# A change to a kernel

A Trainium2 kernel in raw Bass. Each change is traced through the code before it is run; then its result is given, and at the end why.

## The inputs

The reference program's inputs, by name, type and shape:

~~~text
L0_attn_x: float32 [16, 256, 128]
L0_attn_w_qkv: float32 [128, 384]
L0_attn_w_out: float32 [128, 128]
L0_attn_b_out: float32 [128]
L0_attn_proj: float32 [16, 8, 32]
L0_ffn_router_w: float32 [8, 128]
L0_ffn_router_b: float32 [8]
L0_ffn_temperature: float32 [1]
L0_ffn_wg: float32 [8, 128, 256]
L0_ffn_wp: float32 [8, 128, 256]
L0_ffn_wo: float32 [8, 256, 128]
~~~

## The kernel

This version passes the check below.

~~~python
from contextlib import ExitStack
import concourse.bass as bass
from concourse import mybir
F32 = mybir.dt.float32
I32 = mybir.dt.int32
ALU = mybir.AluOpType
ACT = mybir.ActivationFunctionType
AX_X = mybir.AxisListType.X
P = 128
LN_EPS = 1e-5
DEN_EPS = 1e-6
GATE_EPS = 1e-8
SINKHORN_ITERS = 3
EXP_LN_TABLE = "natural_log_exp_and_others"
def build_program(nc, x, wqT, wkT, wv, w_out, b_out, proj, router_wT, router_b, temperature, w_expert, out):
    D = wv.shape[0]
    NT = x.shape[1] // D
    NB = NT // 2
    HEADS, F = 16, proj.shape[1]
    HD = D // HEADS
    E = router_wT.shape[1]
    FF = w_expert.shape[2] // 3
    FC = FF // P
    FEAT = HEADS * F
    CH = FEAT // P
    HC = HEADS // CH
    VC = HC * HD
    AUG = VC + HC
    TOPK = 2
    ST = 256
    SLOT_TILES = (NT * P * TOPK - E) // ST + E
    GROUP = 4
    NG = NT // GROUP
    RING = 8
    ROUTED = 2
    LINKS = 8
    EARLY = 8
    slots_x = nc.dram_tensor("slots_x", [SLOT_TILES * ST, D], F32, kind="Internal").ap()
    slots_y = nc.dram_tensor("slots_y", [SLOT_TILES * ST, D], F32, kind="Internal").ap()
    with ExitStack() as ctx:
        def sb(name, shape, dt=F32):
            return ctx.enter_context(nc.sbuf_tensor(name, shape, dt))
        def sem(name):
            return ctx.enter_context(nc.semaphore(name))
        ident = sb("ident", [P, P])
        ones = sb("ones", [P, P])
        earlier = sb("earlier", [P, P])
        head_of_row = sb("head_of_row", [P, HEADS])
        chunk_mask = sb("chunk_mask", [P, AUG])
        rank_of_expert = sb("rank_of_expert", [P, E])
        tile_number = sb("tile_number", [P, SLOT_TILES, E])
        scan_keep = sb("scan_keep", [P, E, NT])
        eps_tile = sb("eps_tile", [P, 1])
        zeros = sb("zeros", [P, 2 * D])
        acc = sb("acc", [P, NT, D])
        xn = sb("xn", [P, NT, D])
        xnT = sb("xnT", [P, NT * P])
        wqT_sb, wkT_sb, wv_sb, w_out_sb = (sb(n, [P, D]) for n in ("wqT_sb", "wkT_sb", "wv_sb", "w_out_sb"))
        b_out_sb = sb("b_out_sb", [P, D])
        proj_sb = sb("proj_sb", [P, F])
        proj_diag = sb("proj_diag", [P, HEADS, F])
        w_feat = sb("w_feat", [P, 2, FEAT])
        router_sb = sb("router_sb", [P, E])
        router_b_sb = sb("router_b_sb", [P, E])
        temp_sb = sb("temp_sb", [P, 1])
        temp_lim = sb("temp_lim", [P, 1])
        inv_temp = sb("inv_temp", [P, 1])
        stats = sb("stats", [P, NT, 6])
        moments = sb("moments", [P, NT, 2])
        std = sb("std", [P, NT])
        rstd = sb("rstd", [P, NT])
        xT_stage = [sb(f"xT_stage{i}", [P, 2 * P]) for i in range(2)]
        v_aug = [sb(f"v_aug{i}", [P, 2, CH, AUG]) for i in range(2)]
        neg_max = [sb(f"neg_max{n}", [P, HEADS]) for n in range(4)]
        z_sb = [sb(f"z_sb{n}", [P, FEAT]) for n in range(4)]
        feat = [[sb(f"feat{i}_{n}", [P, FEAT]) for n in range(4)] for i in range(2)]
        kv_sb = [sb(f"kv_sb{i}", [P, CH, AUG]) for i in range(2)]
        qT_sb = [sb(f"qT_sb{h}", [P, CH * P]) for h in range(2)]
        den = sb("den", [P, 2 * CH, HC])
        inv_den = sb("inv_den", [P, 2 * CH, HC])
        att = sb("att", [P, 2 * P])
        attT = sb("attT", [P, 2 * P])
        W = NT * E
        scores = sb("scores", [P, W])
        row_max, row_sum, row_ln = (sb(n, [P, NT]) for n in ("row_max", "row_sum", "row_ln"))
        row_shift, row_exp, row_log = (sb(n, [P, W]) for n in ("row_shift", "row_exp", "row_log"))
        col_negmax, col_sum, col_ln = (sb(n, [P, 1]) for n in ("col_negmax", "col_sum", "col_ln"))
        col_exp, col_log = (sb(n, [P, 2 * P]) for n in ("col_exp", "col_log"))
        gate_exp, gates, rest = (sb(n, [P, W]) for n in ("gate_exp", "gates", "rest"))
        gate_sum, gate_inv, best_rank = (sb(n, [P, NT]) for n in ("gate_sum", "gate_inv", "best_rank"))
        top = [sb(f"top{k}", [P, NT]) for k in range(TOPK)]
        chosen = [sb(f"chosen{k}", [P, W]) for k in range(TOPK)]
        is_best, ranked, mask = (sb(n, [P, W]) for n in ("is_best", "ranked", "mask"))
        top_sum, top_inv = sb("top_sum", [P, NT]), sb("top_inv", [P, NT])
        weight = [sb(f"weight{k}", [P, NT]) for k in range(TOPK)]
        totals, prefix, start = (sb(n, [P, E, NT]) for n in ("totals", "prefix", "start"))
        position, picked = sb("position", [P, W]), [sb(f"picked{k}", [P, W]) for k in range(TOPK)]
        padded_i, tiles_i = sb("padded_i", [P, E], I32), sb("tiles_i", [P, E], I32)
        tiles_f, tiles_end, first_slot = (sb(n, [P, E]) for n in ("tiles_f", "tiles_end", "first_slot"))
        slot_f = [sb(f"slot_f{k}", [P, NT]) for k in range(TOPK)]
        slot_i = [sb(f"slot_i{k}", [P, NT], I32) for k in range(TOPK)]
        past = sb("past", [P, SLOT_TILES, E])
        expert_f = sb("expert_f", [P, SLOT_TILES])
        expert_i = sb("expert_i", [P, SLOT_TILES], I32)
        w_up = [sb(f"w_up{i}", [P, 2 * FF]) for i in range(2)]
        w_down = [sb(f"w_down{i}", [P, FF]) for i in range(2)]
        x_tile = [sb(f"x_tile{i}", [P, 2, D]) for i in range(2)]
        xT_tile = [sb(f"xT_tile{i}", [P, ST]) for i in range(2)]
        gate_act = [sb(f"gate_act{i}", [P, FC * ST]) for i in range(2)]
        hidden = [sb(f"hidden{i}", [P, FC, ST]) for i in range(2)]
        y_tile = [sb(f"y_tile{i}", [P, 2, D]) for i in range(2)]
        y_back = sb("y_back", [P, RING, TOPK, D])
        bank = [ctx.enter_context(nc.psum_tensor(f"bank{i}", [P, 512], F32)) for i in range(8)]
        V_BANK, Z_BANK, QT_BANK, KV_BANK, ROUTE_BANK = 0, 1, 5, 6, 7
        ND = CH * AUG
        x_landed = [sem(f"x_landed{g}") for g in range(NG)]
        weights_landed, zeros_landed = sem("weights_landed"), sem("zeros_landed")
        zeros_set, consts_set, ident_set, chunk_mask_set = (
            sem(n) for n in ("zeros_set", "consts_set", "ident_set", "chunk_mask_set"))
        stats_done, moments_done, std_done, rstd_done, xn_ready = (
            sem(n) for n in ("stats_done", "moments_done", "std_done", "rstd_done", "xn_ready"))
        xnT_ready, xnT_copied, scores_ready, base_added = (
            sem(n) for n in ("xnT_ready", "xnT_copied", "scores_ready", "base_added"))
        diag_ready, w_feat_ready, w_feat_copied = sem("diag_ready"), sem("w_feat_ready"), sem("w_feat_copied")
        xT_staged = [sem(f"xT_staged{i}") for i in range(2)]
        z_ready, z_negmax, z_shifted, feat_ready = (
            sem(n) for n in ("z_ready", "z_negmax", "z_shifted", "feat_ready"))
        v_ready, v_copied, kv_ready, kv_masked = (sem(n) for n in ("v_ready", "v_copied", "kv_ready", "kv_masked"))
        qT_ready, qT_copied, nd_ready, den_step, att_ready = (
            sem(n) for n in ("qT_ready", "qT_copied", "nd_ready", "den_step", "att_ready"))
        attT_ready, attT_copied, proj_ready, acc_added = (
            sem(n) for n in ("attT_ready", "attT_copied", "proj_ready", "acc_added"))
        route_step = sem("route_step")
        row_shifted, row_exped, row_summed, row_lned, row_normed = (
            sem(n) for n in ("row_shifted", "row_exped", "row_summed", "row_lned", "row_normed"))
        cols_in, col_maxed, col_summed, col_lned, col_normed, rows_in = (
            sem(n) for n in ("cols_in", "col_maxed", "col_summed", "col_lned", "col_normed", "rows_in"))
        gates_exped, mask_ready, counts_ready, slots_ready, experts_ready = (
            sem(n) for n in ("gates_exped", "mask_ready", "counts_ready", "slots_ready", "experts_ready"))
        scattered = sem("scattered")
        w_up_landed = [sem(f"w_up_landed{i}") for i in range(2)]
        w_down_landed = [sem(f"w_down_landed{i}") for i in range(2)]
        rows_landed = [sem(f"rows_landed{i}") for i in range(2)]
        y_stored = [sem(f"y_stored{i}") for i in range(2)]
        xT_ready, xT_copied, up_ready, relu_done, hidden_ready, y_ready, y_copied = (
            sem(n) for n in ("xT_ready", "xT_copied", "up_ready", "relu_done", "hidden_ready", "y_ready", "y_copied"))
        gathered = [sem(f"gathered{i}") for i in range(RING)]
        first_added, combined, out_stored = sem("first_added"), sem("combined"), sem("out_stored")
        N_WEIGHTS = 9
        def routing_tile(j):
            return (j % 2) * NB + j // 2
        def by_tile(t):
            return t[:, :].rearrange("p (i e) -> p i e", e=E)
        def wide(t, n):
            return t[:, :].unsqueeze(2).broadcast_to([P, t.shape[1], n])
        def over_tiles(t, n):
            return t[:, :].unsqueeze(1).broadcast_to([P, n, t.shape[1]])
        def late(v, n):
            return not isinstance(v, int) or v >= n
        def attend_early(engine, step):
            step(-1, -1, 1, back=False, tail=False, route=True)
            step(0, 0, 0, tail=False, route=True)
            for b in range(1, ROUTED):
                step(b, b // 2, b % 2, route=True)
            with engine.Fori(ROUTED // 2, EARLY // 2 - 1) as i:
                step(2 * i, i, 0)
                step(2 * i + 1, i, 1)
            step(EARLY - 2, EARLY // 2 - 1, 0)
            step(EARLY - 1, EARLY // 2 - 1, 1, front=False)
            step(EARLY, EARLY // 2, 0, front=False, back=False)
        def attend_late(step):
            for b in range(EARLY - 1, NB + 1):
                step(b, b // 2, b % 2, front=b + 1 < NB, back=EARLY <= b < NB, tail=b > EARLY)
        def experts(engine, step):
            step(0, 0, 0)
            step(1, 0, 1)
            with engine.Fori(1, SLOT_TILES // 2 - 2) as i:
                step(2 * i, i, 0)
                step(2 * i + 1, i, 1)
            for k in range(SLOT_TILES // 2 * 2 - 4, SLOT_TILES):
                step(k, k // 2, k % 2)
        block = ctx.enter_context(nc.Block())
        @block.sync
        def _(sp):
            for g in range(NG):
                cols = slice(g * GROUP * D, (g + 1) * GROUP * D)
                sp.dma_start(acc[:, g * GROUP:(g + 1) * GROUP, :].rearrange("p j d -> p (j d)"),
                             x[:, cols]).then_inc(x_landed[g], 16)
            sp.wait_ge(zeros_set, 1)
            ZR = ST * SLOT_TILES // P
            for r in range(0, ZR, 2):
                rows = slots_x.rearrange("(p r) d -> p (r d)", p=P)
                sp.dma_start(rows[:, r * D:(r + 2) * D], zeros[:, :]).then_inc(zeros_landed, 16)
            def stage(f_half, par):
                f = 2 * f_half + par
                sp.wait_ge(z_ready, 4 * (f - 1))
                sp.wait_ge(v_ready, f - 1)
                src = xnT[:, bass.ds(f * (2 * P), 2 * P)]
                sp.dma_start(xT_stage[par][:, :], src).then_inc(xT_staged[par], 16)
            sp.wait_ge(xnT_copied, NG)
            with sp.Fori(ROUTED // 2, EARLY // 2 - 1) as i:
                stage(i, 1)
                stage(i + 1, 0)
            expert_reg = sp.alloc_register("expert_reg")
            ys = slots_y.rearrange("(k t p) d -> k p t d", t=2, p=P)
            xs = slots_x.rearrange("(k t p) d -> k p t d", t=2, p=P)
            def load_rows(k, par):
                if late(k, 2):
                    sp.wait_ge(xT_ready, k - 1)
                sp.dma_start(x_tile[par][:, :, :],
                             xs[bass.ds(k, 1), :, :, :].rearrange("a p t d -> (a p) t d"))\
                    .then_inc(rows_landed[par], 16)
            def expert_of(k):
                sp.reg_load(expert_reg, expert_i[0:1, bass.ds(k, 1)])
                return bass.ds(sp.snap(expert_reg, min_val=0, max_val=E - 1), 1)
            def load_up(k, par):
                e = expert_of(k)
                if late(k, 2):
                    sp.wait_ge(up_ready, 2 * k - 2)
                sp.dma_start(w_up[par][:, :], w_expert[e, :, 0:2 * FF].rearrange("a p n -> (a p) n"))\
                    .then_inc(w_up_landed[par], 16)
            def load_down(k, par):
                e = expert_of(k)
                if late(k, 2):
                    sp.wait_ge(y_ready, k - 1)
                sp.dma_start(w_down[par][:, :], w_expert[e, :, 2 * FF:3 * FF].rearrange("a p n -> (a p) n"))\
                    .then_inc(w_down_landed[par], 16)
            def store_tile(k, par):
                sp.wait_ge(y_copied, k + 1)
                sp.dma_start(ys[bass.ds(k, 1), :, :, :].rearrange("a p t d -> (a p) t d"),
                             y_tile[par][:, :, :]).then_inc(y_stored[par], 16)
            def expert_step(k, k_half, par):
                if not isinstance(k, int) or k + 4 < SLOT_TILES:
                    load_rows(k + 4, par)
                if not isinstance(k, int) or k + 3 < SLOT_TILES:
                    load_up(k + 3, 1 - par)
                if not isinstance(k, int) or k + 2 < SLOT_TILES:
                    load_down(k + 2, par)
                store_tile(k, par)
            sp.wait_ge(experts_ready, 1)
            load_up(0, 0)
            load_up(1, 1)
            load_down(0, 0)
            load_down(1, 1)
            sp.wait_ge(scattered, 16 * NT * TOPK)
            for k in range(4):
                load_rows(k, k % 2)
            load_up(2, 0)
            experts(sp, expert_step)
            for g in range(NG):
                sp.wait_ge(combined, GROUP * (g + 1))
                cols = slice(g * GROUP * D, (g + 1) * GROUP * D)
                sp.dma_start(out[:, cols], acc[:, g * GROUP:(g + 1) * GROUP, :].rearrange("p j d -> p (j d)"))\
                    .then_inc(out_stored, 16)
            sp.wait_ge(out_stored, 16 * NG)
        @block.gpsimd
        def _(pool):
            pool.memset(zeros[:, :], 0.0).then_inc(zeros_set, 1)
            pool.memset(ident[:, :], 0.0).then_inc(zeros_set, 1)
            pool.memset(eps_tile[:, :], LN_EPS).then_inc(consts_set, 1)
            pool.memset(ones[:, :], 1.0).then_inc(consts_set, 1)
            pool.memset(head_of_row[:, :], 1.0).then_inc(zeros_set, 1)
            pool.memset(earlier[:, :], 1.0).then_inc(zeros_set, 1)
            pool.memset(scan_keep[:, :, :], 1.0).then_inc(zeros_set, 1)
            for i in range(2):
                pool.memset(v_aug[i][:, :, :, VC:AUG], 1.0).then_inc(consts_set, 1)
            pool.wait_ge(zeros_set, 5)
            pool.affine_select(out=ident[:, :], in_=ident[:, :], compare_op=ALU.not_equal, fill=1.0, base=0,
                               pattern=[[-1, P]], channel_multiplier=1).then_inc(ident_set, 1)
            pool.affine_select(out=head_of_row[:, :], in_=head_of_row[:, :], compare_op=ALU.is_ge, fill=0.0, base=0,
                               pattern=[[-HD, HEADS]], channel_multiplier=1).then_inc(zeros_set, 1)
            pool.affine_select(out=earlier[:, :], in_=earlier[:, :], compare_op=ALU.is_ge, fill=0.0, base=-1,
                               pattern=[[1, P]], channel_multiplier=-1).then_inc(consts_set, 1)
            pool.wait_ge(zeros_set, 6)
            pool.affine_select(out=head_of_row[:, :], in_=head_of_row[:, :], compare_op=ALU.is_ge, fill=0.0,
                               base=HD - 1, pattern=[[HD, HEADS]], channel_multiplier=-1).then_inc(ident_set, 1)
            pool.memset(scan_keep[:, :, 0:1], 0.0).then_inc(consts_set, 1)
            pool.iota(rank_of_expert[:, :], pattern=[[-1, E]], base=E, channel_multiplier=0,
                      allow_small_or_imprecise_dtypes=True).then_inc(consts_set, 1)
            pool.iota(tile_number[:, :, :], pattern=[[1, SLOT_TILES], [0, E]], base=0, channel_multiplier=0,
                      allow_small_or_imprecise_dtypes=True).then_inc(consts_set, 1)
            pool.wait_ge(weights_landed, 16 * N_WEIGHTS)
            for g in range(NG):
                tiles = acc[:, g * GROUP:(g + 1) * GROUP, :]
                pool.wait_ge(xn_ready, g + 1)
                pool.tensor_tensor(tiles, tiles, xn[:, g * GROUP:(g + 1) * GROUP, :], ALU.add)\
                    .then_inc(base_added, 1)
                pool.wait_ge(base_added, 2 * g + 1)
                pool.tensor_tensor(tiles, tiles, over_tiles(b_out_sb, GROUP), ALU.add).then_inc(base_added, 1)
            pool.wait_ge(slots_ready, TOPK)
            pool.wait_ge(zeros_landed, 16 * (ST * SLOT_TILES // P // 2))
            for j in range(NT):
                i = routing_tile(j)
                for k in range(TOPK):
                    pool.indirect_dma_start(slots_x, bass.IndirectOffsetOnAxis(slot_i[k][:, i:i + 1], 0),
                                            xn[:, j, :], None).then_inc(scattered, 16)
            pool.wait_ge(y_stored[0], 16 * ((SLOT_TILES + 1) // 2))
            pool.wait_ge(y_stored[1], 16 * (SLOT_TILES // 2))
            for j in range(NT):
                i = routing_tile(j)
                if j >= RING:
                    pool.wait_ge(combined, j - RING + 1)
                for k in range(TOPK):
                    pool.indirect_dma_start(y_back[:, j % RING, k, :], None, slots_y,
                                            bass.IndirectOffsetOnAxis(slot_i[k][:, i:i + 1], 0))\
                        .then_inc(gathered[j % RING], 16)
            for r in range(RING):
                pool.wait_ge(gathered[r], 16 * TOPK * (NT // RING))
        CONSTS = 8
        @block.tensor
        def _(pe):
            pe.wait_ge(weights_landed, 16 * N_WEIGHTS)
            pe.wait_ge(diag_ready, 1)
            diag = proj_diag[:, :, :].rearrange("p h f -> p (h f)")
            pe.matmul(bank[2][:, :], wkT_sb[:, :], diag, start=True, stop=True).then_inc(w_feat_ready, 1)
            pe.matmul(bank[3][:, :], wqT_sb[:, :], diag, start=True, stop=True).then_inc(w_feat_ready, 1)
            def transposes(g):
                if g >= 2:
                    pe.wait_ge(xnT_copied, g - 1)
                pe.wait_ge(xn_ready, g + 1)
                for t in range(GROUP):
                    mm = pe.transpose(bank[g % 2][:, t * P:(t + 1) * P], xn[:, g * GROUP + t, :], ident[:, :])
                mm.then_inc(xnT_ready, 1)
            def router(g):
                pe.wait_ge(xnT_copied, g + 1)
                for t in range(GROUP):
                    j = g * GROUP + t
                    i = routing_tile(j)
                    mm = pe.matmul(bank[ROUTE_BANK][:, i * E:(i + 1) * E], xnT[:, j * P:(j + 1) * P],
                                   router_sb[:, :], start=True, stop=True)
                mm.then_inc(scores_ready, 1)
            pe.wait_ge(ident_set, 1)
            for g in range(NG + 1):
                if g < NG:
                    transposes(g)
                if g >= 1:
                    router(g - 1)
            def xT(f, par, half):
                if isinstance(f, int):
                    return xnT[:, (2 * f + half) * P:(2 * f + half + 1) * P]
                return xT_stage[par][:, half * P:(half + 1) * P]
            def z(n, f, f_half, par):
                if n == 0 and not isinstance(f, int):
                    pe.wait_ge(xT_staged[par], 16 * (f_half + par - ROUTED // 2))
                if late(f, 1):
                    pe.wait_ge(z_shifted, 4 * f + n - 3)
                pe.matmul(bank[Z_BANK + n][:, :], xT(f, par, n % 2),
                          w_feat[:, n // 2, :], start=True, stop=True).then_inc(z_ready, 1)
            def v(f, par):
                if late(f, 1):
                    pe.wait_ge(v_copied, f)
                for h in range(2):
                    mm = pe.matmul(bank[V_BANK][:, h * P:(h + 1) * P], xT(f, par, h),
                                   wv_sb[:, :], start=True, stop=True)
                mm.then_inc(v_ready, 1)
            def kv(b, par):
                pe.wait_ge(feat_ready, 4 * b + 2)
                pe.wait_ge(v_copied, b + 1)
                if late(b, 1):
                    pe.wait_ge(att_ready, b)
                if isinstance(b, int) and b == EARLY:
                    pe.wait_ge(y_copied, SLOT_TILES)
                for c in range(CH):
                    for h in range(2):
                        mm = pe.matmul(bank[KV_BANK][:, c * AUG:(c + 1) * AUG], feat[par][h][:, c * P:(c + 1) * P],
                                       v_aug[par][:, h, c, :], start=(h == 0), stop=(h == 1))
                mm.then_inc(kv_ready, 1)
            def qT(h, b, par):
                pe.wait_ge(feat_ready, 4 * b + 3 + h)
                if h == 1:
                    pe.wait_ge(qT_copied, 2 * b + 1)
                elif late(b, 2):
                    pe.wait_ge(acc_added, b - 1)
                for c in range(CH):
                    mm = pe.transpose(bank[QT_BANK][:, c * P:(c + 1) * P],
                                      feat[par][2 + h][:, c * P:(c + 1) * P], ident[:, :])
                mm.then_inc(qT_ready, 1)
            def numden(b, par):
                pe.wait_ge(qT_copied, 2 * b + 2)
                pe.wait_ge(kv_masked, b + 1)
                for h in range(2):
                    for c in range(CH):
                        at = ND + (h * CH + c) * AUG
                        mm = pe.matmul(bank[KV_BANK][:, at:at + AUG], qT_sb[h][:, c * P:(c + 1) * P],
                                       kv_sb[par][:, c, :], start=True, stop=True)
                mm.then_inc(nd_ready, 1)
            def attention_T(b):
                pe.wait_ge(att_ready, b + 1)
                for h in range(2):
                    mm = pe.transpose(bank[V_BANK][:, (2 + h) * P:(3 + h) * P], att[:, h * P:(h + 1) * P],
                                      ident[:, :])
                mm.then_inc(attT_ready, 1)
            def project(b, last):
                pe.wait_ge(attT_copied, b + 1)
                if not last:
                    pe.wait_ge(qT_copied, 2 * b + 4)
                for h in range(2):
                    mm = pe.matmul(bank[QT_BANK][:, h * P:(h + 1) * P], attT[:, h * P:(h + 1) * P],
                                   w_out_sb[:, :], start=True, stop=True)
                mm.then_inc(proj_ready, 1)
            def route_link(n):
                part = n % 5
                if n >= 5 * SINKHORN_ITERS:
                    if n == 5 * SINKHORN_ITERS + 1:
                        pe.wait_ge(mask_ready, 1)
                        pe.matmul(bank[ROUTE_BANK][:, 0:W], earlier[:, :], mask[:, :], start=True, stop=True)
                        pe.matmul(bank[ROUTE_BANK][:, W:2 * W], ones[:, :], mask[:, :], start=True, stop=True)\
                            .then_inc(counts_ready, 1)
                elif part == 2:
                    pe.wait_ge(row_normed, n // 5 + 1)
                    for h in range(2):
                        mm = pe.transpose(bank[ROUTE_BANK][:, h * P:(h + 1) * P], row_log[:, h * P:(h + 1) * P],
                                          ident[:, :])
                    mm.then_inc(cols_in, 1)
                elif part == 4:
                    pe.wait_ge(col_normed, n // 5 + 1)
                    for h in range(2):
                        mm = pe.transpose(bank[ROUTE_BANK][:, W + h * P:W + (h + 1) * P],
                                          col_log[:, h * P:(h + 1) * P], ident[:, :])
                    mm.then_inc(rows_in, 1)
            def step(b, b_half, par, front=True, back=True, tail=True, route=False):
                f, f_half, f_par = b + 1, b_half + par, 1 - par
                link = LINKS * f if route else None
                if front:
                    z(0, f, f_half, f_par)
                if route and link >= 1:
                    route_link(link - 1)
                if front:
                    z(1, f, f_half, f_par)
                if route:
                    for n in range(3):
                        route_link(link + n)
                    z(2, f, f_half, f_par)
                if back:
                    kv(b, par)
                if front:
                    v(f, f_par)
                if tail:
                    attention_T(b - 1)
                if back:
                    qT(0, b, par)
                if route:
                    route_link(link + 3)
                    route_link(link + 4)
                    z(3, f, f_half, f_par)
                elif front:
                    z(2, f, f_half, f_par)
                if back:
                    qT(1, b, par)
                if route:
                    route_link(link + 5)
                    route_link(link + 6)
                elif front:
                    z(3, f, f_half, f_par)
                if tail:
                    project(b - 1, last=not back)
                if back:
                    numden(b, par)
            pe.wait_ge(w_feat_copied, 2)
            attend_early(pe, step)
            def rows_T(k, k_half, par):
                pe.wait_ge(rows_landed[par], 16 * (k_half + 1))
                if late(k, 2):
                    pe.wait_ge(xT_copied, k - 1)
                for t in range(2):
                    mm = pe.transpose(bank[par][:, t * P:(t + 1) * P], x_tile[par][:, t, :], ident[:, :])
                mm.then_inc(xT_ready, 1)
            def up(k, k_half, par):
                pe.wait_ge(xT_copied, k + 1)
                pe.wait_ge(w_up_landed[par], 16 * (k_half + 1))
                if late(k, 2):
                    pe.wait_ge(hidden_ready, k - 1)
                for half in range(2):
                    for c in range(FC):
                        at = half * FF + c * P
                        mm = pe.matmul(bank[2 + 2 * half + par][:, c * ST:(c + 1) * ST], w_up[par][:, at:at + P],
                                       xT_tile[par][:, :], start=True, stop=True)
                    mm.then_inc(up_ready, 1)
            def down(k, k_half, par):
                pe.wait_ge(w_down_landed[par], 16 * (k_half + 1))
                pe.wait_ge(hidden_ready, k + 1)
                if late(k, 2):
                    pe.wait_ge(y_copied, k - 1)
                for t in range(2):
                    for c in range(FC):
                        mm = pe.matmul(bank[6 + par][:, t * D:(t + 1) * D], hidden[par][:, c, t * P:(t + 1) * P],
                                       w_down[par][:, c * D:(c + 1) * D], start=(c == 0), stop=(c == FC - 1))
                mm.then_inc(y_ready, 1)
            def expert_step(k, k_half, par):
                if not isinstance(k, int) or k + 2 < SLOT_TILES:
                    rows_T(k + 2, k_half + 1, par)
                if not isinstance(k, int) or k + 1 < SLOT_TILES:
                    up(k + 1, k_half + par, 1 - par)
                down(k, k_half, par)
            pe.wait_ge(acc_added, EARLY)
            rows_T(0, 0, 0)
            rows_T(1, 0, 1)
            up(0, 0, 0)
            experts(pe, expert_step)
            attend_late(step)
        @block.scalar
        def _(act):
            for dst, src in ((router_sb[:, :], router_wT), (wkT_sb[:, :], wkT), (wqT_sb[:, :], wqT),
                             (proj_sb[:, :], proj), (wv_sb[:, :], wv), (w_out_sb[:, :], w_out),
                             (b_out_sb[:, :], b_out.broadcast_to([P, D])),
                             (router_b_sb[:, :], router_b.broadcast_to([P, E])),
                             (temp_sb[:, :], temperature.broadcast_to([P, 1]))):
                act.dma_start(dst, src).then_inc(weights_landed, 16)
            act.wait_ge(consts_set, CONSTS)
            def root(g):
                act.wait_ge(moments_done, g + 1)
                tiles = slice(g * GROUP, (g + 1) * GROUP)
                act.activation(std[:, tiles], moments[:, tiles, 1], ACT.Sqrt, bias=eps_tile[:, :])\
                    .then_inc(std_done, 1)
            def copy_xnT(g):
                act.wait_ge(xnT_ready, g + 1)
                act.copy(xnT[:, g * GROUP * P:(g + 1) * GROUP * P], bank[g % 2][:, :]).then_inc(xnT_copied, 1)
            for g in range(NG + 2):
                if g < NG:
                    root(g)
                if g >= 2:
                    copy_xnT(g - 2)
            act.preload_act_table_set(EXP_LN_TABLE)
            for n in range(2):
                act.wait_ge(w_feat_ready, n + 1)
                act.copy(w_feat[:, n, :], bank[2 + n][:, :]).then_inc(w_feat_copied, 1)
            def features(n, f, par):
                act.wait_ge(z_shifted, 4 * f + n + 1)
                if late(f, 2):
                    if n < 2:
                        act.wait_ge(kv_ready, f - 1)
                    else:
                        act.wait_ge(qT_ready, 2 * f - 4 + n - 1)
                act.activation(feat[par][n][:, :], z_sb[n][:, :], ACT.Exp).then_inc(feat_ready, 1)
            def copy_v(f, par):
                act.wait_ge(v_ready, f + 1)
                if late(f, 2):
                    act.wait_ge(kv_ready, f - 1)
                act.copy(v_aug[par][:, :, :, 0:VC], bank[V_BANK][:, 0:2 * P]
                         .rearrange("p (h c v) -> p h c v", h=2, c=CH)).then_inc(v_copied, 1)
            def copy_qT(h, b):
                act.wait_ge(qT_ready, 2 * b + h + 1)
                if late(b, 1):
                    act.wait_ge(nd_ready, b)
                act.copy(qT_sb[h][:, :], bank[QT_BANK][:, :]).then_inc(qT_copied, 1)
            def copy_attT(b):
                act.wait_ge(attT_ready, b + 1)
                if late(b, 1):
                    act.wait_ge(proj_ready, b)
                act.copy(attT[:, :], bank[V_BANK][:, 2 * P:4 * P]).then_inc(attT_copied, 1)
            def route_link(n):
                it, part = n // 5, n % 5
                if n == 5 * SINKHORN_ITERS:
                    act.wait_ge(rows_in, SINKHORN_ITERS)
                    act.activation(gate_exp[:, :], bank[ROUTE_BANK][:, W:2 * W], ACT.Exp).then_inc(gates_exped, 1)
                elif n < 5 * SINKHORN_ITERS:
                    if part == 0:
                        act.wait_ge(row_shifted, it + 1)
                        act.activation(row_exp[:, :], row_shift[:, :], ACT.Exp).then_inc(row_exped, 1)
                    elif part == 1:
                        act.wait_ge(row_summed, it + 1)
                        act.activation(row_ln[:, :], row_sum[:, :], ACT.Ln).then_inc(row_lned, 1)
                    elif part == 3:
                        act.wait_ge(col_maxed, it + 1)
                        act.activation(col_exp[:, :], bank[ROUTE_BANK][:, 0:W], ACT.Exp, bias=col_negmax[:, :],
                                       accum_out=col_sum[:, :]).then_inc(col_summed, 1)
                        act.wait_ge(col_summed, it + 1)
                        act.activation(col_ln[:, :], col_sum[:, :], ACT.Ln).then_inc(col_lned, 1)
            def step(b, b_half, par, front=True, back=True, tail=True, route=False):
                f, f_par = b + 1, 1 - par
                link = LINKS * f if route else None
                def links(*slots):
                    for n in slots:
                        if route:
                            route_link(link + n)
                links(0)
                if front:
                    features(0, f, f_par)
                links(1, 2)
                if front:
                    features(1, f, f_par)
                links(3, 4)
                if tail:
                    copy_attT(b - 1)
                if front:
                    copy_v(f, f_par)
                if back:
                    copy_qT(0, b)
                if route:
                    features(2, f, f_par)
                    links(5, 6)
                if back:
                    copy_qT(1, b)
                if front and not route:
                    features(2, f, f_par)
                if front:
                    features(3, f, f_par)
                links(7)
            attend_early(act, step)
            def copy_xT(k, par):
                act.wait_ge(xT_ready, k + 1)
                if late(k, 2):
                    act.wait_ge(up_ready, 2 * k - 2)
                act.copy(xT_tile[par][:, :], bank[par][:, 0:ST]).then_inc(xT_copied, 1)
            def relu(k, par):
                act.wait_ge(up_ready, 2 * k + 1)
                if late(k, 2):
                    act.wait_ge(hidden_ready, k - 1)
                act.activation(gate_act[par][:, :], bank[2 + par][:, :], ACT.Relu).then_inc(relu_done, 1)
            def expert_step(k, k_half, par):
                if not isinstance(k, int) or k + 2 < SLOT_TILES:
                    copy_xT(k + 2, par)
                if not isinstance(k, int) or k + 1 < SLOT_TILES:
                    relu(k + 1, 1 - par)
            copy_xT(0, 0)
            copy_xT(1, 1)
            relu(0, 0)
            experts(act, expert_step)
            attend_late(step)
        @block.vector
        def _(dve):
            dve.memset(chunk_mask[:, :], 0.0).then_inc(chunk_mask_set, 1)
            dve.wait_ge(chunk_mask_set, 1)
            for m in range(HC):
                rows = slice(F * m, F * (m + 1))
                dve.memset(chunk_mask[rows, HD * m:HD * (m + 1)], 1.0).then_inc(chunk_mask_set, 1)
                dve.memset(chunk_mask[rows, VC + m:VC + m + 1], 1.0).then_inc(chunk_mask_set, 1)
            def statistics(g):
                dve.wait_ge(x_landed[g], 16)
                for t in range(GROUP):
                    ins = dve.bn_stats(stats[:, g * GROUP + t, :], acc[:, g * GROUP + t, :])
                ins.then_inc(stats_done, 1)
                dve.wait_ge(stats_done, g + 1)
                for t in range(GROUP):
                    ins = dve.bn_aggr(moments[:, g * GROUP + t, :], stats[:, g * GROUP + t, :])
                ins.then_inc(moments_done, 1)
            def normalise(g):
                tiles = slice(g * GROUP, (g + 1) * GROUP)
                dve.wait_ge(std_done, g + 1)
                dve.reciprocal(rstd[:, tiles], std[:, tiles]).then_inc(rstd_done, 1)
                dve.wait_ge(rstd_done, g + 1)
                for t in range(GROUP):
                    j = g * GROUP + t
                    ins = dve.tensor_scalar(xn[:, j, :], acc[:, j, :], moments[:, j, 0:1], rstd[:, j:j + 1],
                                            ALU.subtract, ALU.mult)
                ins.then_inc(xn_ready, 1)
            for g in range(NG + 1):
                if g < NG:
                    statistics(g)
                if g >= 1:
                    normalise(g - 1)
                if g == 1:
                    dve.wait_ge(weights_landed, 16 * N_WEIGHTS)
                    dve.wait_ge(ident_set, 2)
                    dve.tensor_tensor(proj_diag[:, :, :], over_tiles(proj_sb, HEADS), wide(head_of_row, F), ALU.mult)\
                        .then_inc(diag_ready, 1)
            def z(n, f, link=None):
                args = bank[Z_BANK + n][:, :].rearrange("p (h f) -> p h f", f=F)
                dve.wait_ge(z_ready, 4 * f + n + 1)
                dve.tensor_reduce(neg_max[n][:, :], args, AX_X, ALU.max, negate=True).then_inc(z_negmax, 1)
                if link is not None:
                    route_link(link + 2 * n)
                dve.wait_ge(z_negmax, 4 * f + n + 1)
                if late(f, 1):
                    dve.wait_ge(feat_ready, 4 * f + n - 3)
                dve.tensor_tensor(z_sb[n][:, :].rearrange("p (h f) -> p h f", f=F), args, wide(neg_max[n], F), ALU.add)\
                    .then_inc(z_shifted, 1)
                if link is not None:
                    route_link(link + 2 * n + 1)
            def mask_kv(b, par):
                dve.wait_ge(kv_ready, b + 1)
                if late(b, 2):
                    dve.wait_ge(nd_ready, b - 1)
                dve.tensor_tensor(kv_sb[par][:, :, :], bank[KV_BANK][:, 0:CH * AUG].rearrange("p (c a) -> p c a", c=CH),
                                  over_tiles(chunk_mask, CH), ALU.mult).then_inc(kv_masked, 1)
            def divide(b):
                nd = bank[KV_BANK][:, ND:ND + 2 * CH * AUG].rearrange("p (c a) -> p c a", a=AUG)
                dve.wait_ge(nd_ready, b + 1)
                dve.tensor_scalar(den[:, :, :], nd[:, :, VC:AUG], DEN_EPS, None, ALU.add).then_inc(den_step, 1)
                dve.wait_ge(den_step, 2 * b + 1)
                dve.reciprocal(inv_den[:, :, :], den[:, :, :]).then_inc(den_step, 1)
                dve.wait_ge(den_step, 2 * b + 2)
                if late(b, 1):
                    dve.wait_ge(attT_ready, b)
                dve.tensor_tensor(att[:, :].rearrange("p (c m d) -> p c m d", c=2 * CH, m=HC),
                                  nd[:, :, 0:VC].rearrange("p c (m d) -> p c m d", m=HC),
                                  inv_den[:, :, :].unsqueeze(3).broadcast_to([P, 2 * CH, HC, HD]), ALU.mult)\
                    .then_inc(att_ready, 1)
            def add_projection(b):
                dve.wait_ge(proj_ready, b + 1)
                tiles = acc[:, bass.ds(2 * b, 2), :]
                dve.tensor_tensor(tiles, bank[QT_BANK][:, 0:2 * P].rearrange("p (t d) -> p t d", t=2), tiles, ALU.add)\
                    .then_inc(acc_added, 1)
            own = [0]
            def settle(ins):
                own[0] += 1
                ins.then_inc(route_step, 1)
                dve.wait_ge(route_step, own[0])
            def choose(k, values):
                settle(dve.tensor_reduce(top[k][:, :], by_tile(values), AX_X, ALU.max))
                settle(dve.tensor_tensor(by_tile(is_best), by_tile(values), wide(top[k], E), ALU.is_equal))
                settle(dve.tensor_tensor(by_tile(ranked), by_tile(is_best), over_tiles(rank_of_expert, NT), ALU.mult))
                settle(dve.tensor_reduce(best_rank[:, :], by_tile(ranked), AX_X, ALU.max))
                settle(dve.tensor_tensor(by_tile(chosen[k]), by_tile(ranked), wide(best_rank, E), ALU.is_equal))
            def route_link(n):
                it, part = n // 5, n % 5
                if n < 5 * SINKHORN_ITERS:
                    if part == 0:
                        if it == 0:
                            src = scores[:, :]
                        else:
                            dve.wait_ge(rows_in, it)
                            src = bank[ROUTE_BANK][:, W:2 * W]
                        src = src.rearrange("p (i e) -> p i e", e=E)
                        settle(dve.tensor_reduce(row_max[:, :], src, AX_X, ALU.max))
                        dve.tensor_tensor(by_tile(row_shift), src, wide(row_max, E), ALU.subtract)\
                            .then_inc(row_shifted, 1)
                    elif part == 1:
                        dve.wait_ge(row_exped, it + 1)
                        dve.tensor_reduce(row_sum[:, :], by_tile(row_exp), AX_X, ALU.add).then_inc(row_summed, 1)
                    elif part == 2:
                        dve.wait_ge(row_lned, it + 1)
                        dve.tensor_tensor(by_tile(row_log), by_tile(row_shift), wide(row_ln, E), ALU.subtract)\
                            .then_inc(row_normed, 1)
                    elif part == 3:
                        dve.wait_ge(cols_in, it + 1)
                        dve.tensor_reduce(col_negmax[:, :], bank[ROUTE_BANK][:, 0:W], AX_X, ALU.max, negate=True)\
                            .then_inc(col_maxed, 1)
                    elif part == 4:
                        dve.wait_ge(col_lned, it + 1)
                        dve.tensor_scalar(col_log[:, :], bank[ROUTE_BANK][:, 0:W], col_negmax[:, :], col_ln[:, :],
                                          ALU.add, ALU.subtract).then_inc(col_normed, 1)
                elif n == 5 * SINKHORN_ITERS:
                    dve.wait_ge(gates_exped, 1)
                    settle(dve.tensor_reduce(gate_sum[:, :], by_tile(gate_exp), AX_X, ALU.add))
                    settle(dve.tensor_scalar(gate_sum[:, :], gate_sum[:, :], GATE_EPS, None, ALU.add))
                    settle(dve.reciprocal(gate_inv[:, :], gate_sum[:, :]))
                    settle(dve.tensor_tensor(by_tile(gates), by_tile(gate_exp), wide(gate_inv, E), ALU.mult))
                    choose(0, gates)
                elif n == 5 * SINKHORN_ITERS + 1:
                    settle(dve.scalar_tensor_tensor(rest[:, :], chosen[0][:, :], -4.0, gates[:, :], ALU.mult, ALU.add))
                    choose(1, rest)
                    dve.tensor_tensor(mask[:, :], chosen[0][:, :], chosen[1][:, :], ALU.add).then_inc(mask_ready, 1)
                elif n == 5 * SINKHORN_ITERS + 2:
                    place()
                elif n == 5 * SINKHORN_ITERS + 3:
                    settle(dve.tensor_tensor(top_sum[:, :], top[0][:, :], top[1][:, :], ALU.add))
                    settle(dve.tensor_scalar(top_sum[:, :], top_sum[:, :], GATE_EPS, None, ALU.add))
                    settle(dve.reciprocal(top_inv[:, :], top_sum[:, :]))
                    for k in range(TOPK):
                        settle(dve.tensor_tensor(weight[k][:, :], top[k][:, :], top_inv[:, :], ALU.mult))
            def place():
                dve.wait_ge(counts_ready, 1)
                settle(dve.tensor_copy(totals[:, :, :].rearrange("p e i -> p i e"),
                                       bank[ROUTE_BANK][:, W:2 * W].rearrange("p (i e) -> p i e", e=E)))
                settle(dve.tensor_tensor_scan(prefix[:, :, :].rearrange("p e i -> p (e i)"),
                                              scan_keep[:, :, :].rearrange("p e i -> p (e i)"),
                                              totals[:, :, :].rearrange("p e i -> p (e i)"), 0.0, ALU.mult, ALU.add))
                settle(dve.tensor_scalar(padded_i[:, :], prefix[:, :, NT - 1], float(ST - 1), None, ALU.add))
                settle(dve.tensor_scalar(tiles_i[:, :], padded_i[:, :], ST.bit_length() - 1, None,
                                         ALU.logical_shift_right))
                settle(dve.tensor_copy(tiles_f[:, :], tiles_i[:, :]))
                settle(dve.tensor_tensor_scan(tiles_end[:, :], ones[:, 0:E], tiles_f[:, :], 0.0, ALU.mult, ALU.add))
                settle(dve.tensor_tensor(first_slot[:, :], tiles_end[:, :], tiles_f[:, :], ALU.subtract))
                settle(dve.tensor_scalar(first_slot[:, :], first_slot[:, :], float(ST), None, ALU.mult))
                settle(dve.tensor_tensor(start[:, :, :], prefix[:, :, :], totals[:, :, :], ALU.subtract))
                settle(dve.tensor_tensor(start[:, :, :], start[:, :, :], wide(first_slot, NT), ALU.add))
                settle(dve.tensor_tensor(by_tile(position), bank[ROUTE_BANK][:, 0:W].rearrange("p (i e) -> p i e", e=E),
                                         start[:, :, :].rearrange("p e i -> p i e"), ALU.add))
                for k in range(TOPK):
                    settle(dve.tensor_tensor(picked[k][:, :], chosen[k][:, :], position[:, :], ALU.mult))
                    settle(dve.tensor_reduce(slot_f[k][:, :], by_tile(picked[k]), AX_X, ALU.add))
                    dve.tensor_copy(slot_i[k][:, :], slot_f[k][:, :]).then_inc(slots_ready, 1)
                settle(dve.tensor_tensor(past[:, :, :], tile_number[:, :, :], over_tiles(tiles_end, SLOT_TILES), ALU.is_ge))
                settle(dve.tensor_reduce(expert_f[:, :], past[:, :, :], AX_X, ALU.add))
                dve.tensor_scalar(expert_i[:, :], expert_f[:, :], float(E - 1), None, ALU.min).then_inc(experts_ready, 1)
            def step(b, b_half, par, front=True, back=True, tail=True, route=False):
                f = b + 1
                link = LINKS * f if route else None
                if tail:
                    divide(b - 1)
                if front:
                    z(0, f, link)
                    z(1, f, link)
                if back:
                    mask_kv(b, par)
                if front:
                    z(2, f, link)
                    z(3, f, link)
                if tail:
                    add_projection(b - 1)
            dve.wait_ge(chunk_mask_set, 1 + 2 * HC)
            dve.wait_ge(consts_set, CONSTS)
            settle(dve.tensor_scalar(temp_lim[:, :], temp_sb[:, :], 0.1, None, ALU.max))
            settle(dve.reciprocal(inv_temp[:, :], temp_lim[:, :]))
            dve.wait_ge(scores_ready, NG)
            settle(dve.tensor_tensor(by_tile(scores), bank[ROUTE_BANK][:, 0:W].rearrange("p (i e) -> p i e", e=E),
                                     over_tiles(router_b_sb, NT), ALU.add))
            settle(dve.tensor_scalar(scores[:, :], scores[:, :], inv_temp[:, :], None, ALU.mult))
            dve.wait_ge(base_added, 2 * NG)
            attend_early(dve, step)
            def multiply(k, par):
                dve.wait_ge(relu_done, k + 1)
                dve.wait_ge(up_ready, 2 * k + 2)
                if late(k, 2):
                    dve.wait_ge(y_ready, k - 1)
                dve.tensor_tensor(hidden[par][:, :, :].rearrange("p c s -> p (c s)"), bank[4 + par][:, :],
                                  gate_act[par][:, :], ALU.mult).then_inc(hidden_ready, 1)
            def copy_y(k, k_half, par):
                dve.wait_ge(y_ready, k + 1)
                if late(k, 2):
                    dve.wait_ge(y_stored[par], 16 * k_half)
                dve.tensor_copy(y_tile[par][:, :, :].rearrange("p t d -> p (t d)"), bank[6 + par][:, 0:2 * D])\
                    .then_inc(y_copied, 1)
            def expert_step(k, k_half, par):
                if not isinstance(k, int) or k + 1 < SLOT_TILES:
                    multiply(k + 1, 1 - par)
                copy_y(k, k_half, par)
            multiply(0, 0)
            experts(dve, expert_step)
            def add_row(j, k, done):
                i = routing_tile(j)
                dve.scalar_tensor_tensor(acc[:, j, :], y_back[:, j % RING, k, :], weight[k][:, i:i + 1],
                                         acc[:, j, :], ALU.mult, ALU.add).then_inc(done, 1)
            def combine(g):
                tiles = range(g * GROUP, (g + 1) * GROUP)
                dve.wait_ge(acc_added, (g + 1) * GROUP // 2)
                for j in tiles:
                    dve.wait_ge(gathered[j % RING], 16 * TOPK * (j // RING + 1))
                    add_row(j, 0, first_added)
                for j in tiles:
                    dve.wait_ge(first_added, j + 1)
                    add_row(j, 1, combined)
            def late_step(b, b_half, par, front, back, tail):
                step(b, b_half, par, front=front, back=back, tail=tail)
                if EARLY <= b < EARLY + LATE_GROUPS:
                    combine(b - EARLY)
            LATE_GROUPS = min(NG, NB + 1 - EARLY, EARLY - 1)
            attend_late(late_step)
            for g in range(LATE_GROUPS, NG):
                combine(g)
def kernel(L0_attn_x, L0_attn_w_qkv, L0_attn_w_out, L0_attn_b_out, L0_attn_proj, L0_ffn_router_w, L0_ffn_router_b,
           L0_ffn_temperature, L0_ffn_wg, L0_ffn_wp, L0_ffn_wo):
    import numpy as np
    import concourse.bacc as bacc
    from concourse.bass_utils import run_bass_kernel_spmd
    x = np.asarray(L0_attn_x)
    B, T, D = x.shape
    NT = B * T // P
    w_qkv = np.asarray(L0_attn_w_qkv)
    wg, wp, wo = (np.asarray(a) for a in (L0_ffn_wg, L0_ffn_wp, L0_ffn_wo))
    E, _, FF = wg.shape
    wo_rows = wo.reshape(E, FF // P, P, D).transpose(0, 2, 1, 3).reshape(E, P, FF // P * D)
    arrays = {
        "x_dram": x.reshape(NT, P, D).transpose(1, 0, 2).reshape(P, NT * D),
        "wqT_dram": w_qkv[:, 0:D].T,
        "wkT_dram": w_qkv[:, D:2 * D].T,
        "wv_dram": w_qkv[:, 2 * D:3 * D],
        "w_out_dram": np.asarray(L0_attn_w_out),
        "b_out_dram": np.asarray(L0_attn_b_out).reshape(1, D),
        "proj_dram": np.asarray(L0_attn_proj).reshape(D, -1),
        "router_wT_dram": np.asarray(L0_ffn_router_w).T,
        "router_b_dram": np.asarray(L0_ffn_router_b).reshape(1, E),
        "temperature_dram": np.asarray(L0_ffn_temperature).reshape(1, 1),
        "w_expert_dram": np.concatenate([wg, wp, wo_rows], axis=2),
    }
    arrays = {n: np.ascontiguousarray(a) for n, a in arrays.items()}
    nc = bacc.Bacc("TRN2", target_bir_lowering=False, num_devices=1)
    args = [nc.dram_tensor(n, a.shape, mybir.dt.from_np(a.dtype), kind="ExternalInput").ap() for n, a in arrays.items()]
    out = nc.dram_tensor("out_dram", (P, NT * D), F32, kind="ExternalOutput").ap()
    build_program(nc, *args, out)
    r = run_bass_kernel_spmd(nc, [arrays], core_ids=[0])
    got = np.asarray(r.results[0]["out_dram"])
    return got.reshape(P, NT, D).transpose(1, 0, 2).reshape(B, T, D)
~~~

## The check

Each version is built for the chip and then run in the instruction-level simulator with its race detector on. The run must end, and the outputs must be finite and agree with the reference within bounds. A version can fail by a data race, a semaphore race, a deadlock, NaN or inf, wrong values, a read of memory that it has not written, or a refusal by the build. The simulator fills memory that was never written with NaN and refuses most reads of bytes that still belong to an earlier tile.

## Change 1, to the kernel above

~~~diff
--- before.py
+++ after.py
@@ -467,7 +467,7 @@
                 mm.then_inc(xT_ready, 1)
             def up(k, k_half, par):
                 pe.wait_ge(xT_copied, k + 1)
-                pe.wait_ge(w_up_landed[par], 16 * (k_half + 1))
+                pass
                 if late(k, 2):
                     pe.wait_ge(hidden_ready, k - 1)
                 for half in range(2):
~~~

### Trace

1. The diff has one hunk. In the tensor engine's `up(k, k_half, par)`, `pe.wait_ge(w_up_landed[par], 16 * (k_half + 1))` becomes `pass`. It touches the SBUF buffers `w_up[0]` and `w_up[1]`, the semaphores `w_up_landed[0]` and `w_up_landed[1]`, and the matmuls into banks 2 to 5.

2. Who writes `w_up`? Only `load_up` on the sync queue: `sp.dma_start(w_up[par][:, :], w_expert[e, :, 0:2 * FF]...).then_inc(w_up_landed[par], 16)`. Who reads it? Only `up`, through `w_up[par][:, at:at + P]`. Who waits on `w_up_landed`? A search of the sync, gpsimd, scalar and vector blocks finds no other wait; the removed line was the only one.

3. Does another wait order the landing indirectly for k = 0? What remains in `up(0, 0, 0)` is `pe.wait_ge(xT_copied, 1)`. `xT_copied` comes from `copy_xT(0, 0)` after `xT_ready` >= 1, which comes from `rows_T(0, 0, 0)` after `rows_landed[0]` >= 16. That is the completion of `load_rows(0, 0)`, issued on the sync queue after `load_up(0, 0)`, `load_up(1, 1)`, `load_down(0, 0)`, `load_down(1, 1)` and the wait `scattered >= 16 * NT * TOPK`.

4. Does issue order on sync supply completion order? The Trainium skill's DMA page says no: data descriptors carry no barrier, completion is not FIFO per issuing engine, and only the full completion semaphore tells that data has landed. `load_rows` completing therefore says nothing formal about `load_up`. In time, `load_up(0, 0)` is probably long finished, since all the scatters come between `experts_ready` and the row loads or run beside them. The values at k = 0 would likely be right, yet the write and the read are unordered for a detector that goes by semaphores.

5. Does the scatter wait order it? `scattered` is incremented by gpsimd's indirect DMAs, which wait on `slots_ready` and `zeros_landed`; neither depends on `w_up_landed`. That path closes nothing.

6. Middle trips. `expert_step(k)` on sync issues `load_rows(k + 4, par)`, then `load_up(k + 3, 1 - par)`. The latter waits `up_ready >= 2 * (k + 3) - 2 = 2k + 4`, that is, until `up(k + 1)` has finished both halves, because it reuses the buffer of k + 1. So write-after-read is still protected. The read side, `up(k + 3)`, now waits `xT_copied >= k + 4`, a chain to `rows_landed` for tile k + 3, whose load was issued in sync step k - 1, before this `load_up`. It also waits `hidden_ready >= k + 2`, a chain to `up(k + 1)`. Neither follows the new weights.

7. Take k = 0: `load_up(3, 1)` waits `up_ready >= 4`, so it starts after `up(1, 0, 1)`. On the tensor queue `up(1)` belongs to step 0, `up(2)` to step 1 and `up(3)` to step 2. Between them stand `down(0)`, `rows_T(3)`, `down(1)` and `rows_T(4)`. `down(2)` is after `up(3)`, so the wait on `w_down_landed` for tile 2 comes too late to help. `rows_T(4)` waits `rows_landed[0]` for `load_rows(4, 0)`, issued before `load_up(3, 1)`. No completion of a DMA issued after it is required, and even that would not prove landing.

8. Could the store path help? `y_stored` feeds vector's `copy_y`, whose wait for tile k is on stores two tiles back; `store_tile(0, 0)` follows `load_up(3, 1)` in issue only. Issue order is not completion, so the ordering stays absent.

9. Does the missing wait upset other semaphores? `w_up_landed` keeps being incremented with no waiter, so no wait count can be met by a wrong increment. Nothing waits for ever, since only a wait was taken away. Deadlock closes, and so does a semaphore race at a wait. Shapes, banks and operands are untouched, so the build has nothing new to refuse.

10. Which symptom first? For k = 0 the buffer was never written before the first load; if the read came early it would meet NaN or unwritten memory, but the scatter stage makes that unlikely. Later an early read would take the previous expert's weights, giving wrong values. Both need timing; the absent order exists on every schedule, from the first `up` against `load_up(0, 0)` onward.

11. Weighing: the DMA write of `w_up[par]` and the matmul read of it have no edge between them in any trip, and the race detector is on. The forecast is a data race on `w_up`, ahead of wrong values or an unwritten read.

Verdict before the run: it fails with a data race (chance of passing: 3 in 100).

### Result

The version failed with a data race.

~~~text
RaceCondition: Single-core race (core 0)
READ(w_up0) without proper synchronization with prior op WRITE(w_up0) that updates w_up_landed0 to 32, but this READ only waited on w_up_landed0 >= 16. The prior op is SDMA packets on HWDGE queue of SP (qSPDynamicHW) engines 0,1,2,3,4,5,6,7,8,9,10,11,12,13,14,15 (#59 on engine 0).
Prior Instruction I-192 :  SP DMACopy out=[dt.float32@w_up0_set:[[512, 128], [1, 512]], R64[SP_bcreg0_lo:SP_bcreg0_hi]] in=[dt.float32@w_expert_dram_set:R[SP_tmp_190][[768, 128], [1, 512]], R64[SP_bcreg0_lo:SP_bcreg0_hi]] queue=qSPDynamicHW mode=Copy oob_is_err=True cce_op=AluOpType.bypass single_packet=False ant_dge_precooked=True  update:S[w_up_landed0]+=16
Current Instruction I-1411 :  PE Matmult wait:S[hidden_ready]>=1 out=[dt.float32@bank2_set:[[512, 128], [1, 256]]] in=[dt.float32@xT_tile0_set:[[256, 128], [1, 256]], dt.float32@w_up0_set:[[512, 128], [1, 128]]] start_tensor_calc=True stop_tensor_calc=True tile_size=(128, 128) tile_position=(0, 0) 
~~~

## Why change 1 failed

Another version passed the same check. Against the failing version:

~~~diff
--- before.py
+++ after.py
@@ -467,9 +467,9 @@
                 mm.then_inc(xT_ready, 1)
             def up(k, k_half, par):
                 pe.wait_ge(xT_copied, k + 1)
-                pass
-                if late(k, 2):
-                    pe.wait_ge(hidden_ready, k - 1)
+                pe.wait_ge(w_up_landed[par], 16 * (k_half + 1))
+                if late(k, 2):
+                    pass
                 for half in range(2):
                     for c in range(FC):
                         at = half * FF + c * P
~~~

The removed line was the only wait on `w_up_landed`. The reported matmul waits `hidden_ready` >= 1 and reads `w_up0` into `bank2`: in `up`, `hidden_ready` >= k - 1 gives k = 2, so it is `up(2)`. The racing write is `load_up(2, 0)`, the second increment of `w_up_landed0`, to 32.

That load is issued after `for k in range(4): load_rows(k, k % 2)`. The waits that `up(2)` inherits reach `rows_landed` for tiles 0 to 3 and `w_down_landed` for tile 0, all from DMAs issued earlier on the sync queue. None shows that `load_up(2, 0)` landed.

The credited 16 is `load_up(0, 0)`. It precedes the row loads, and all of these DMAs have 128 partitions, so k = 16. The DMA page says a semaphore increment lands only after every earlier write from its engine, so `rows_landed` covers it. That the checker reasons this way is likely, inferred from its message.

The restored `pe.wait_ge(w_up_landed[par], 16 * (k_half + 1))` asks for 32 here and cures the fault. The `hidden_ready` line that the same hunk drops is unrelated: `down(k-2)`, earlier on the queue, already waits `hidden_ready` >= k - 1.

Nothing that `up(2)` still waits on proves that landing, so a chip could multiply by tile 0's weights, left in `w_up[0]` (not run).

The trace in hindsight. Steps 2, 6 and 7 decided it: one wait existed, and from the third tile on the inherited waits reach only earlier-issued DMAs.

Step 4 ends falsely: `load_rows` "says nothing formal about `load_up`", and the write and the read "are unordered for a detector". Both use k = 16, and the increments land after earlier writes of each engine, so full `rows_landed` covers `load_up(0, 0)` and `load_up(1, 1)`.

Step 7's "even that would not prove landing" is false for a later 16-engine load on that queue, for the same reason. Step 8's "in issue only" errs likewise: the full count of `store_tile(0, 0)` would cover `load_up(3, 1)`. Its conclusion holds because `up(3)` does not wait for that store.

Steps 10 and 11 each hold a false phrase: "from the first `up`" and "in any trip". The first uncovered trip is `up(2)`; the message credits 16 and lacks 32.

The trace never took up `load_up(2, 0)`, the reported write. The report at `up(2)`, with 16 credited, shows that the checker took k = 0 as ordered.

To carry over. When a wait on a DMA semaphore is removed, place each load in its queue's issue order against the completions the reader still inherits: a full count from a later 16-engine DMA covers an earlier load, but an earlier one never covers a later load. Follow the prologue until the first load issued behind the others.
